# A change to a kernel

A Trainium2 kernel in Tile. Each change is traced through the code before it is run; then its result is given, and at the end why.

## The inputs

From the reference program:

~~~python
kernel_name = 'mk_perceiver_d2_seqx_r4_3895b4'
~~~

The reference program's inputs, by name, type and shape:

~~~text
x: float32 [64, 32, 256]
ctx_1024: float32 [64, 257, 256]
mask_SxS2_ik1: int32 [32, 257]
L0_xattn_Wq: float32 [256, 256]
L0_xattn_bq: float32 [256]
L0_xattn_Wk: float32 [256, 256]
L0_xattn_bk: float32 [256]
L0_xattn_Wv: float32 [256, 256]
L0_xattn_bv: float32 [256]
L0_attn_ln1_g: float32 [256]
L0_attn_ln1_b: float32 [256]
L0_attn_ln2_g: float32 [256]
L0_attn_ln2_b: float32 [256]
L0_attn_time_decay: float32 [256]
L0_attn_time_first: float32 [256]
L0_attn_tm_k: float32 [1, 1, 256]
L0_attn_tm_v: float32 [1, 1, 256]
L0_attn_tm_r: float32 [1, 1, 256]
L0_attn_Wk: float32 [256, 256]
L0_attn_Wv: float32 [256, 256]
L0_attn_Wr: float32 [256, 256]
L0_attn_Wo: float32 [256, 256]
L0_attn_cm_k: float32 [1, 1, 256]
L0_attn_cm_r: float32 [1, 1, 256]
L0_attn_Wck: float32 [1024, 256]
L0_attn_Wcr: float32 [256, 256]
L0_attn_Wcv: float32 [256, 1024]
L0_ffn_Wg: float32 [256, 8]
L0_ffn_We: float32 [8, 256, 256]
L0_ffn_be: float32 [8, 256]
L1_xattn_wq: float32 [256, 256]
L1_xattn_wk: float32 [128, 256]
L1_xattn_wv: float32 [128, 256]
L1_xattn_wo: float32 [256, 256]
L1_xattn_ln_gamma: float32 [256]
L1_xattn_ln_beta: float32 [256]
L1_attn_in_proj_w: float32 [1024, 256]
L1_attn_in_proj_b: float32 [1024]
L1_attn_conv_w: float32 [512, 1, 4]
L1_attn_conv_b: float32 [512]
L1_attn_x_proj_w: float32 [33, 512]
L1_attn_x_proj_b: float32 [33]
L1_attn_A_log: float32 [512, 16]
L1_attn_D: float32 [512]
L1_attn_out_proj_w: float32 [256, 512]
L1_attn_out_proj_b: float32 [256]
L1_attn_ln_gamma: float32 [256]
L1_attn_ln_beta: float32 [256]
L1_ffn_gate_w: float32 [8, 256]
L1_ffn_gate_b: float32 [8]
L1_ffn_rms_w: float32 [8]
L1_ffn_w1: float32 [8, 256, 512]
L1_ffn_b1: float32 [8, 512]
L1_ffn_w2: float32 [8, 512, 256]
L1_ffn_b2: float32 [8, 256]
~~~

## The kernel

This version passes the check below. Parts that the changes do not touch are left out, as marked.

~~~python
from contextlib import ExitStack
import concourse.bass as bass
import concourse.tile as tile
from concourse import mybir
from concourse.masks import make_identity
from concourse._compat import with_exitstack
F32 = mybir.dt.float32
BF16 = mybir.dt.bfloat16
I32 = mybir.dt.int32
AF = mybir.ActivationFunctionType
ALU = mybir.AluOpType
AX = mybir.AxisListType
P = 128
NB, T, S, D = 64, 32, 257, 256
NTOK = NB * T
NT = NTOK // P
NBLK = 4
BT = NTOK // NBLK
NEG = -1.0e9
BIG = -1.0e38
MAGIC = 12582912.0
LN_EPS = 1e-5
RMS_EPS = 1e-6
F32_EPS = 1.1920928955078125e-07
_CHAN = [
# ... lines 26 to 38 left out
NCHAN = _n
class Ctx:
    pass
def _consts(k):
    nc, c = k.nc, k.const
    k.ident = c.tile([P, P], F32, name="ident", tag="ident")
    make_identity(nc, k.ident)
    k.identb = c.tile([P, P], BF16, name="identb", tag="identb")
    nc.vector.tensor_copy(k.identb, k.ident)
    k.ones = c.tile([P, P], F32, name="ones", tag="ones")
    nc.gpsimd.memset(k.ones, 1.0)
    k.eps = {}
    for j, e in enumerate((LN_EPS, RMS_EPS, F32_EPS)):
        k.eps[e] = c.tile([P, 1], F32, name=f"eps{j}", tag=f"eps{j}")
        nc.gpsimd.memset(k.eps[e], e)
    k.bmask = c.tile([P, 4], F32, name="bmask", tag="bmask")
    nc.vector.tensor_reduce(k.bmask, k.ident.rearrange("p (j n) -> p j n", n=32), AX.X, ALU.add)
    k.chan = c.tile([P, NCHAN], F32, name="chan", tag="chan")
    nc.scalar.dma_start(k.chan, k.i["chan"])
def _chan(k, name, j=0):
    at = CHAN_AT[name] + j
    return k.chan[:, at : at + 1]
def _rsqrt(k, out, in_, scale, eps):
    n = in_.shape[0]
    k.nc.scalar.activation(out, in_, AF.Sqrt, bias=k.eps[eps][:n], scale=scale)
    k.nc.vector.reciprocal(out, out)
def _stats(k, tiles, tag):
    nc = k.nc
    mv = k.small.tile([P, 4, 2], F32, name="mv", tag=f"mv{tag}")
    for j, t in enumerate(tiles):
        st = k.small.tile([P, 6], F32, name="st", tag="st")
        nc.vector.bn_stats(st, t)
        nc.vector.bn_aggr(mv[:, j, :], st)
    rstd = k.small.tile([P, 4], F32, name="rstd", tag=f"rstd{tag}")
    _rsqrt(k, rstd, mv[:, :, 1], 1.0, LN_EPS)
    return mv, rstd
def _norm(k, out, x, mv, rstd, j):
    k.nc.vector.tensor_scalar(out, x, mv[:, j, 0:1], rstd[:, j : j + 1], ALU.subtract, ALU.mult)
def _to_channels(k, tiles, evac):
    for c in range(2):
        ps = k.psa.tile([P, BT], F32, name="tps", tag="a")
        for j, t in enumerate(tiles):
            k.nc.tensor.transpose(ps[:, j * P : (j + 1) * P], t[:, c * P : (c + 1) * P], k.ident)
        evac(c, ps)
def _load_w(k, pool, name, nk, n, eng=None):
    t = pool.tile([P, nk, n], F32, name=f"w_{name}", tag=f"w_{name}")
    (eng or k.nc.sync).dma_start(t, k.i[name].rearrange("(k p) n -> p k n", p=P))
    return t
def stage0(k):
    nc, i = k.nc, k.i
    with ExitStack() as es:
        w = es.enter_context(k.tc.tile_pool(name="w0", bufs=1))
        blk = es.enter_context(k.tc.tile_pool(name="blk0", bufs=2))
        ld = es.enter_context(k.tc.tile_pool(name="ld0", bufs=2))
        wk = es.enter_context(k.tc.tile_pool(name="wk0", bufs=2))
# ... lines 94 to 96 left out
        bv = w.tile([1, D], F32, name="bv", tag="bv")
        nc.scalar.dma_start(bv, i["L0_xattn_bv"])
        mask = w.tile([P, S], I32, name="mask", tag="mask")
        for j in range(4):
            nc.scalar.dma_start(mask[32 * j : 32 * j + 32, :], i["mask_SxS2_ik1"])
        off = w.tile([P, S], I32, name="off", tag="off")
        nc.vector.tensor_scalar(off, mask, 0.0, None, ALU.is_equal)
        neg = w.tile([P, S], F32, name="neg", tag="neg")
        nc.gpsimd.memset(neg, NEG)
        for b in range(NBLK):
# ... lines 107 to 109 left out
            for j in range(4):
                t = wk.tile([P, D], F32, name="xn", tag="xn", bufs=4)
                _norm(k, t, xs[j], mv, rstd, j)
                xn.append(t)
            xnT = blk.tile([P, 2, BT], F32, name="xnT", tag="xnT", bufs=1)
            _to_channels(k, xn, lambda c, ps: nc.scalar.copy(xnT[:, c, :], ps))
            qT = blk.tile([P, 2, BT], F32, name="qT", tag="qT", bufs=1)
            for o in range(2):
                ps = k.psa.tile([P, BT], F32, name="qps", tag="a")
# ... lines 119 to 121 left out
            qk = blk.tile([P, 2, BT], F32, name="qk", tag="qk")
            for d in range(2):
                ps = k.psa.tile([P, BT], F32, name="qkps", tag="a")
# ... lines 125 to 127 left out
            qb = k.small.tile([P, 4], F32, name="qb", tag="qb")
            ps = k.psb.tile([P, 4], F32, name="qbps", tag="b")
# ... lines 130 to 136 left out
            for j in range(4):
                g = 4 * b + j
                cT = ld.tile([P, 4, 2, S], F32, name="cT", tag="cT")
                nc.sync.dma_start(cT, i["ctxT"][g])
                cn = ld.tile([P, 4, 2, D], F32, name="cn", tag="cn")
                for e in range(4):
                    nc.sync.dma_start(cn[:, e], i["ctx"][4 * g + e, 0 : 2 * P, :].rearrange("(m p) d -> p m d", p=P))
                cl = ld.tile([4, D], F32, name="cl", tag="cl")
                nc.sync.dma_start(cl, i["ctx"][4 * g : 4 * g + 4, 2 * P, :])
                _quant_ctx(k, cn.rearrange("p e m d -> p (e m) d"), 8, P, k.cq[:, 8 * g : 8 * g + 8, :], k.cdq[:, 8 * g : 8 * g + 8], wk)
                sc = k.psa.tile([P, S], F32, name="sc", tag="a")
# ... lines 148 to 154 left out
                s = wk.tile([P, S], F32, name="s", tag="s")
                nc.vector.tensor_scalar(s, sc, qb[:, j : j + 1], None, ALU.add)
                nc.vector.copy_predicated(s, off, neg)
                nm = k.small.tile([P, 1], F32, name="nm", tag="nm")
                nc.vector.tensor_reduce(nm, s, AX.X, ALU.max, negate=True)
                sm = k.small.tile([P, 1], F32, name="sm", tag="sm")
                p = wk.tile([P, S], F32, name="p", tag="p")
                nc.scalar.activation(p, s, AF.Exp, bias=nm, accum_out=sm)
                rs = k.small.tile([P, 1], F32, name="rs", tag="rs")
                nc.vector.reciprocal(rs, sm)
                pl = k.small.tile([P, 4], F32, name="pl", tag="pl")
                nc.vector.tensor_scalar(pl, k.bmask, p[:, 2 * P : 2 * P + 1], None, ALU.mult)
                pt_ps = k.psb.tile([P, 3, P], F32, name="pt_ps", tag="b")
# ... lines 168 to 170 left out
                pt = wk.tile([P, 3, P], F32, name="pt", tag="pt")
                nc.scalar.copy(pt[:, 0:2, :], pt_ps[:, 0:2, :])
                nc.scalar.copy(pt[0:4, 2, :], pt_ps[0:4, 2, :])
                av_ps = k.psb.tile([P, D], F32, name="av_ps", tag="b")
# ... lines 175 to 179 left out
                av = wk.tile([P, D], F32, name="av", tag="av")
                nc.scalar.activation(av, av_ps, AF.Copy, scale=rs)
                avT_ps = k.psb.tile([P, 2, P], F32, name="avT_ps", tag="b")
                for c in range(2):
                    nc.tensor.transpose(avT_ps[:, c, :], av[:, c * P : (c + 1) * P], k.ident)
                avT = wk.tile([P, 2, P], F32, name="avT", tag="avT")
                nc.scalar.copy(avT, avT_ps)
                o_ps = k.psb.tile([P, D], F32, name="o_ps", tag="b")
# ... lines 188 to 191 left out
def _quant_ctx(k, src, nt, n, ints, dq, pool):
    nc = k.nc
    ss = k.small.tile([P, 8], F32, name="ss", tag="q_ss")
    for t in range(nt):
        junk = pool.tile([P, D], F32, name="junk", tag="junk", bufs=1)
        nc.scalar.activation(junk[:n], src[:, t, :], AF.Square, accum_out=ss[:n, t : t + 1])
    rr = k.small.tile([P, 8], F32, name="rr", tag="q_rr")
    _rsqrt(k, rr[:n, :nt], ss[:n, :nt], 1.0 / D, RMS_EPS)
    _quant_tail(k, src, nt, n, rr, ints, dq, pool)
def _quant_tail(k, src, nt, n, rr, ints, dq, pool):
    nc = k.nc
    am = k.small.tile([P, 8], F32, name="am", tag="q_am")
# ... lines 204 to 207 left out
    sc = k.small.tile([P, 8], F32, name="qsc", tag="q_sc")
# ... lines 209 to 211 left out
    r = pool.tile([P, nt, D], F32, name="r", tag="q_r", bufs=1)
# ... lines 213 to 215 left out
def _shift_mix(k, pool, hT, names):
    nc = k.nc
    d = pool.tile([P, 2, 16, T], F32, name="d", tag="u")
# ... lines 219 to 225 left out
    for n in names:
        o = pool.tile([P, 2, 16, T], F32, name="mix", tag="u")
# ... lines 228 to 231 left out
def stage1(k):
    nc, i = k.nc, k.i
    with ExitStack() as es:
        w = es.enter_context(k.tc.tile_pool(name="w1", bufs=1))
        u = es.enter_context(k.tc.tile_pool(name="u1", bufs=9))
        wk = es.enter_context(k.tc.tile_pool(name="wk1", bufs=1))
# ... lines 238 to 240 left out
        wdec = w.tile([P, 2], F32, name="wdec", tag="wdec")
# ... lines 242 to 244 left out
        wt = w.tile([P, 2, 16, T + 1], F32, name="wt", tag="wt")
# ... lines 246 to 248 left out
        def padded(name, fill):
            t = w.tile([P, 2, 16, T + 1], F32, name=name, tag=name)
            nc.gpsimd.memset(t, fill)
            return t
        hT, kp = padded("hT", 0.0), padded("kp", BIG)
        e1b, e2b, e2bv, vp = (padded(n, 0.0) for n in ("e1b", "e2b", "e2bv", "vp"))
        def seq(t):
            return t.rearrange("p c b t -> p (c b t)")
        def cur(t):
            return t[:, :, :, 1:].rearrange("p c b t -> p (c b) t")
        def prev(t):
            return t[:, :, :, 0:T].rearrange("p c b t -> p (c b) t")
        def flat(t):
            return t.rearrange("p c b t -> p (c b) t")
        def new(name="u"):
            return u.tile([P, 2, 16, T], F32, name=name, tag="u")
        def new_p(name):
            return u.tile([P, 2, 16, T + 1], F32, name=name, tag="u")
        def project(wname, xT, evac):
            for o in range(2):
                ps = k.psa.tile([P, BT], F32, name="prj", tag="a")
                for c in range(2):
                    nc.tensor.matmul(ps, wT[wname][:, c, o * P : (o + 1) * P], xT[:, c, :], start=c == 0, stop=c == 1)
                evac(o, ps)
        def norm_to(xs, scales, g, b):
            def evac(c, ps):
                nc.scalar.activation(
                    hT[:, c, :, 1:], ps.rearrange("p (b t) -> p b t", t=T), AF.Identity,
                    bias=_chan(k, b, c), scale=_chan(k, g, c),
                )
            hn = []
            for j in range(4):
                t = wk.tile([P, D], F32, name="hn", tag="hn", bufs=4)
                nc.vector.tensor_scalar(t, xs[j], scales[0][:, j, 0:1], scales[1][:, j : j + 1], ALU.subtract, ALU.mult)
                hn.append(t)
            _to_channels(k, hn, evac)
        for b in range(NBLK):
# ... lines 286 to 288 left out
            for j in range(4):
                t = wk.tile([P, D], F32, name="xn", tag="xn", bufs=6)
                _norm(k, t, xs[j], mv, rstd, j)
                xn.append(t)
            r2 = k.small.tile([P, 4], F32, name="r2", tag="r2")
            nc.vector.tensor_tensor(r2, rstd, rstd, ALU.mult)
# ... lines 295 to 299 left out
            def seqs(ps):
                return ps.rearrange("p (b t) -> p b t", t=T)
# ... lines 302 to 305 left out
            pp = new_p("pp")
            nc.vector.tensor_tensor_scan(seq(pp), seq(wt), seq(kp), BIG, ALU.add, ALU.max)
            t1 = new("t1")
            nc.vector.tensor_tensor(flat(t1), prev(pp), cur(wt), ALU.add)
            nc.vector.tensor_tensor(flat(t1), flat(t1), cur(pp), ALU.subtract)
            nc.scalar.activation(cur(e1b), flat(t1), AF.Exp)
            t2 = new("t2")
            nc.gpsimd.tensor_tensor(flat(t2), cur(kp), cur(pp), ALU.subtract)
            nc.scalar.activation(cur(e2b), flat(t2), AF.Exp)
            nc.gpsimd.tensor_tensor(cur(e2bv), cur(e2b), cur(vp), ALU.mult)
            aa, bb = new_p("aa"), new_p("bb")
            nc.vector.tensor_tensor_scan(seq(aa), seq(e1b), seq(e2bv), 0.0, ALU.mult, ALU.add)
            nc.vector.tensor_tensor_scan(seq(bb), seq(e1b), seq(e2b), 0.0, ALU.mult, ALU.add)
            p, e1, e2 = new("p"), new("e1"), new("e2")
            for c in range(2):
                uc = _chan(k, "L0_attn_time_first", c)
                nc.vector.scalar_tensor_tensor(p[:, c], kp[:, c, :, 1:], uc, pp[:, c, :, 0:T], ALU.add, ALU.max)
                nc.vector.scalar_tensor_tensor(e2[:, c], kp[:, c, :, 1:], uc, p[:, c], ALU.add, ALU.subtract)
            nc.gpsimd.tensor_tensor(flat(e1), prev(pp), flat(p), ALU.subtract)
            nc.scalar.activation(e2, e2, AF.Exp)
            nc.scalar.activation(e1, e1, AF.Exp)
            num, den = new("num"), new("den")
            nc.vector.tensor_tensor(flat(den), flat(e1), prev(bb), ALU.mult)
            nc.vector.tensor_tensor(flat(den), flat(den), flat(e2), ALU.add)
            nc.vector.reciprocal(flat(den), flat(den))
            nc.gpsimd.tensor_tensor(flat(e2), flat(e2), cur(vp), ALU.mult)
            nc.vector.tensor_tensor(flat(num), flat(e1), prev(aa), ALU.mult)
            nc.vector.tensor_tensor(flat(num), flat(num), flat(e2), ALU.add)
            nc.gpsimd.tensor_tensor(flat(sr), flat(sr), flat(den), ALU.mult)
            nc.vector.tensor_tensor(flat(num), flat(num), flat(sr), ALU.mult)
            rw = num.rearrange("p c b t -> p c (b t)")
            for j in range(4):
                ps = k.psb.tile([P, D], F32, name="wo", tag="b")
                for c in range(2):
                    nc.tensor.matmul(ps, rw[:, c, j * P : (j + 1) * P], wT["o"][:, c, :], start=c == 0, stop=c == 1)
                nc.vector.tensor_tensor(xn[j], ps, xn[j], ALU.add)
                nc.gpsimd.tensor_tensor(xs[j], xs[j], xn[j], ALU.add)
            mv2, rstd2 = _stats(k, xn, "1b")
            norm_to(xn, (mv2, rstd2), "L0_attn_ln2_g", "L0_attn_ln2_b")
            xk, xr = _shift_mix(k, u, hT, ["L0_attn_cm_k", "L0_attn_cm_r"])
            kk = wk.tile([P, 8, BT], F32, name="kk", tag="kk")
            for h in range(8):
                ps = k.psa.tile([P, BT], F32, name="ck", tag="a")
                for c in range(2):
                    nc.tensor.matmul(ps, wck[:, c, h * P : (h + 1) * P], xk[:, c, :], start=c == 0, stop=c == 1)
                nc.scalar.activation(kk[:, h, :], ps, AF.Relu)
                nc.gpsimd.tensor_tensor(kk[:, h, :], kk[:, h, :], kk[:, h, :], ALU.mult)
            for j in range(4):
                r = slice(j * P, (j + 1) * P)
                ps = k.psb.tile([P, D], F32, name="cr", tag="b")
                for c in range(2):
                    nc.tensor.matmul(ps, xr[:, c, r], wT["cr"][:, c, :], start=c == 0, stop=c == 1)
                sg = wk.tile([P, D], F32, name="sg", tag="sg", bufs=2)
                nc.scalar.activation(sg, ps, AF.Sigmoid)
                ps2 = k.psb.tile([P, D], F32, name="cv", tag="b")
                for h in range(8):
                    nc.tensor.matmul(ps2, kk[:, h, r], wcv[:, h, :], start=h == 0, stop=h == 7)
                nc.vector.tensor_tensor(sg, ps2, sg, ALU.mult)
                nc.gpsimd.tensor_tensor(xs[j], xs[j], sg, ALU.add)
def stage2(k):
    nc, i = k.nc, k.i
    E = 8
    with ExitStack() as es:
        w = es.enter_context(k.tc.tile_pool(name="w2", bufs=1))
        wk = es.enter_context(k.tc.tile_pool(name="wk2", bufs=2))
        wg = _load_w(k, w, "L0_ffn_Wg", 2, E)
        we = w.tile([P, 2, E, D], F32, name="we", tag="we")
        for c in range(2):
            nc.sync.dma_start(we[:, c], i["L0_ffn_We"][:, c * P : (c + 1) * P, :].rearrange("e p d -> p e d"))
        be = w.tile([E, D], F32, name="be", tag="be")
        nc.scalar.dma_start(be, i["L0_ffn_be"])
        before = w.tile([P, E, E], F32, name="before", tag="before")
        nc.gpsimd.memset(before, 0.0)
        for e in range(1, E):
            nc.gpsimd.memset(before[:, e, 0:e], 1.0)
        for b in range(NBLK):
            xs = k.x[4 * b : 4 * b + 4]
            mv, rstd = _stats(k, xs, "2")
            xn = []
            for j in range(4):
                t = wk.tile([P, D], F32, name="xn", tag="xn", bufs=8)
                _norm(k, t, xs[j], mv, rstd, j)
                xn.append(t)
            xT = wk.tile([P, 2, BT], F32, name="xT", tag="xT")
            _to_channels(k, xn, lambda c, ps: nc.scalar.copy(xT[:, c, :], ps))
            lg = k.psb.tile([P, 4, E], F32, name="lg", tag="b")
# ... lines 392 to 394 left out
            def rows(name):
                return k.small.tile([P, 4], F32, name=name, tag=name)
            def over(t):
                return t.unsqueeze(2).to_broadcast([P, 4, E])
            mx, sm = rows("mx"), rows("sm")
            pr = wk.tile([P, 4, E], F32, name="pr", tag="pr")
            nc.vector.tensor_reduce(mx, lg, AX.X, ALU.max)
            nc.vector.tensor_tensor(pr, lg, over(mx), ALU.subtract)
            nc.scalar.activation(pr, pr, AF.Exp)
            nc.vector.tensor_reduce(sm, pr, AX.X, ALU.add)
            nc.vector.reciprocal(sm, sm)
            nc.vector.tensor_tensor(pr, pr, over(sm), ALU.mult)
            mine = pr.unsqueeze(3).to_broadcast([P, 4, E, E])
            other = pr.unsqueeze(2).to_broadcast([P, 4, E, E])
            gt = wk.tile([P, 4, E, E], F32, name="gt", tag="gt")
            eq = wk.tile([P, 4, E, E], F32, name="eq", tag="eq")
            nc.vector.tensor_tensor(gt, other, mine, ALU.is_gt)
            nc.vector.tensor_tensor(eq, other, mine, ALU.is_equal)
            nc.vector.tensor_tensor(eq, eq, before.unsqueeze(1).to_broadcast([P, 4, E, E]), ALU.mult)
            nc.vector.tensor_tensor(gt, gt, eq, ALU.add)
            rank = wk.tile([P, 4, E], F32, name="rank", tag="rank")
            nc.vector.tensor_reduce(rank, gt, AX.X, ALU.add)
            nc.vector.tensor_scalar(rank, rank, 2.0, None, ALU.is_lt)
            nc.vector.tensor_tensor(pr, pr, rank, ALU.mult)
            nc.vector.tensor_reduce(sm, pr, AX.X, ALU.add)
            nc.vector.reciprocal(sm, sm)
            nc.vector.tensor_tensor(pr, pr, over(sm), ALU.mult)
            gT_ps = k.psb.tile([P, BT], F32, name="gT_ps", tag="b")
            for j in range(4):
                nc.tensor.transpose(gT_ps[0:E, j * P : (j + 1) * P], pr[:, j, :], k.ident)
            gT = wk.tile([E, BT], F32, name="gT", tag="gT")
            nc.scalar.copy(gT, gT_ps[0:E, :])
            for j in range(4):
                r = slice(j * P, (j + 1) * P)
                ps = k.psb.tile([P, D], F32, name="beps", tag="b")
                nc.tensor.matmul(ps, gT[:, r], be, start=True, stop=True)
                nc.vector.tensor_tensor(xs[j], ps, xs[j], ALU.add)
                for e in range(0, E, 2):
                    ps = k.psa.tile([P, 2, D], F32, name="weps", tag="a")
# ... lines 434 to 439 left out
def _weights_quant(k, w, wk):
# ... lines 441 to 443 left out
    for n in ("L1_xattn_wqT", "L1_xattn_wkvT", "L1_xattn_woT"):
        raw[n] = wk.tile([P, 2, D], F32, name=f"raw_{n}", tag="raw", bufs=3)
        nc.sync.dma_start(raw[n], i[n].rearrange("(k p) n -> p k n", p=P))
    sums = wk.tile([P, 4], F32, name="wsums", tag="wsums")
    for j, (_, n, lo, hi) in enumerate(parts):
        nc.vector.tensor_reduce(sums[:, j : j + 1], raw[n][:, :, lo:hi], AX.XY, ALU.add, apply_absolute_value=True)
    tot = k.psb.tile([P, 4], F32, name="wtot", tag="b")
    nc.tensor.matmul(tot, k.ones, sums, start=True, stop=True)
    mw = w.tile([P, 4], F32, name="mw", tag="mw")
    for j, (_, n, lo, hi) in enumerate(parts):
        nc.vector.tensor_scalar(mw[:, j : j + 1], tot[:, j : j + 1], 1.0 / ((hi - lo) * D), 1e-5, ALU.mult, ALU.max)
    sc = wk.tile([P, 4], F32, name="wsc", tag="wsc")
    nc.vector.reciprocal(sc, mw)
    wb = {n: w.tile([P, 2, D], BF16, name=f"b_{n}", tag=f"b_{n}") for n in raw}
    for j, (_, n, lo, hi) in enumerate(parts):
        r = wk.tile([P, 2, D], F32, name="wr", tag="wr")[:, :, 0 : hi - lo]
        nc.vector.tensor_scalar(r, raw[n][:, :, lo:hi], sc[:, j : j + 1], MAGIC, ALU.mult, ALU.add)
        nc.vector.tensor_scalar(r, r, MAGIC, 1.0, ALU.subtract, ALU.min)
        nc.vector.tensor_scalar(wb[n][:, :, lo:hi], r, -1.0, None, ALU.max)
    return wb["L1_xattn_wqT"], wb["L1_xattn_wkvT"], wb["L1_xattn_woT"], mw
def stage3(k):
    nc, i = k.nc, k.i
    with ExitStack() as es:
        w = es.enter_context(k.tc.tile_pool(name="w3", bufs=1))
        wk = es.enter_context(k.tc.tile_pool(name="wk3", bufs=2))
        wq, wkv, wo, mw = _weights_quant(k, w, wk)
        gamma = w.tile([P, D], F32, name="gamma", tag="gamma")
        beta = w.tile([P, D], F32, name="beta", tag="beta")
        nc.scalar.dma_start(gamma, i["L1_xattn_ln_gamma"].partition_broadcast(P))
        nc.scalar.dma_start(beta, i["L1_xattn_ln_beta"].partition_broadcast(P))
        half = w.tile([P, 2], F32, name="half", tag="half")
        nc.vector.tensor_reduce(half, k.ident.rearrange("p (i l d) -> p l i d", l=2, d=16), AX.XY, ALU.add)
        diag = w.tile([4, 4, 32], F32, name="diag", tag="diag")
        nc.vector.tensor_copy(diag, k.ident[0:4, 0:4].unsqueeze(2).to_broadcast([4, 4, 32]))
        pick = w.tile([NB, NB, 4], F32, name="pick", tag="pick")
        nc.vector.tensor_copy(pick, k.ident[0:NB, 0:NB].unsqueeze(2).to_broadcast([NB, NB, 4]))
        qsc = w.tile([P, 1], F32, name="qsc", tag="qsc")
        nc.vector.tensor_tensor(qsc, mw[:, 0:1], mw[:, 1:2], ALU.mult)
        nc.vector.tensor_scalar(qsc, qsc, 0.25, None, ALU.mult)
        last = w.tile([NB, 1, D], F32, name="last", tag="last")
        nc.sync.dma_start(last[:, 0, :], i["ctx"][:, 2 * P, :])
        lq = w.tile([NB, 1, D], BF16, name="lq", tag="lq")
        ldq = w.tile([NB, 1], F32, name="ldq", tag="ldq")
        _quant_ctx(k, last, 1, NB, lq, ldq, wk)
        lqT_ps = k.psb.tile([P, 2, NB], BF16, name="lqT_ps", tag="b")
        for c in range(2):
            nc.tensor.transpose(lqT_ps[:, c, :], lq[:, 0, c * P : (c + 1) * P], k.identb[0:NB, 0:NB])
        lqT = w.tile([P, 2, NB], BF16, name="lqT", tag="lqT")
        nc.scalar.copy(lqT, lqT_ps)
        lkv_ps = k.psb.tile([NB, D], F32, name="lkv_ps", tag="b")
        for c in range(2):
            nc.tensor.matmul(lkv_ps, lqT[:, c, :], wkv[:, c, :], start=c == 0, stop=c == 1)
        lkv = w.tile([NB, D], F32, name="lkv", tag="lkv")
        nc.vector.tensor_scalar(lkv, lkv_ps, ldq, None, ALU.mult)
        lkT_ps = k.psb.tile([P, NB], F32, name="lkT_ps", tag="b")
        nc.tensor.transpose(lkT_ps, lkv[:, 0:P], k.ident[0:NB, 0:NB])
        lkT = w.tile([P, NB], F32, name="lkT", tag="lkT")
        nc.scalar.copy(lkT, lkT_ps)
        for b in range(NBLK):
            xs = k.x[4 * b : 4 * b + 4]
            mv, rstd = _stats(k, xs, "3")
            xn = wk.tile([P, 4, D], F32, name="xn", tag="xn")
            for j in range(4):
                _norm(k, xn[:, j, :], xs[j], mv, rstd, j)
            rr = k.small.tile([P, 8], F32, name="rr", tag="q_rr")
# ... lines 509 to 511 left out
            xq = wk.tile([P, 4, D], BF16, name="xq", tag="xq")
            dq = k.small.tile([P, 4], F32, name="dq", tag="dq")
            _quant_tail(k, xn, 4, P, rr, xq, dq, wk)
            nc.vector.tensor_scalar(dq, dq, qsc, None, ALU.mult)
            o4 = wk.tile([P, 4, 4, 2, 2, 16], F32, name="o4", tag="o4")
            for j in range(4):
                g = 4 * b + j
                xqT_ps = k.psb.tile([P, 2, P], BF16, name="xqT_ps", tag="b")
                for c in range(2):
                    nc.tensor.transpose(xqT_ps[:, c, :], xq[:, j, c * P : (c + 1) * P], k.identb)
                xqT = wk.tile([P, 2, P], BF16, name="xqT", tag="xqT")
                nc.scalar.copy(xqT, xqT_ps)
                q_ps = k.psb.tile([P, D], F32, name="q_ps", tag="b")
                for c in range(2):
                    nc.tensor.matmul(q_ps, xqT[:, c, :], wq[:, c, :], start=c == 0, stop=c == 1)
                q = wk.tile([P, D], F32, name="q", tag="q")
                nc.vector.tensor_scalar(q, q_ps, dq[:, j : j + 1], None, ALU.mult)
                qT_ps = k.psb.tile([P, 2, 4, T], F32, name="qT_ps", tag="b")
                for h in range(2):
                    nc.tensor.transpose(qT_ps[:, h].rearrange("p e n -> p (e n)"), q[:, h * P : (h + 1) * P], k.ident)
                qm = wk.tile([P, 4, 2, 2, T], F32, name="qm", tag="qm")
                for l in range(2):
                    nc.vector.tensor_scalar(
                        qm[:, :, l].rearrange("p e g n -> p g e n"), qT_ps, half[:, l : l + 1], None, ALU.mult
                    )
                kT = wk.tile([P, 4, S], F32, name="kT", tag="kT")
                kv = wk.tile([P, 4, 2, D], F32, name="kv", tag="kv")
                for e in range(4):
                    cqT_ps = k.psb.tile([P, 2, 2, P], BF16, name="cqT_ps", tag="b")
# ... lines 541 to 543 left out
                    cqT = wk.tile([P, 2, 2, P], BF16, name="cqT", tag="cqT")
                    nc.scalar.copy(cqT, cqT_ps)
                    for m in range(2):
                        kv_ps = k.psb.tile([P, D], F32, name="kv_ps", tag="b")
                        for c in range(2):
                            nc.tensor.matmul(kv_ps, cqT[:, c, m, :], wkv[:, c, :], start=c == 0, stop=c == 1)
                        at = 8 * g + 2 * e + m
                        nc.scalar.activation(kv[:, e, m, :], kv_ps, AF.Copy, scale=k.cdq[:, at : at + 1])
                    kT_ps = k.psb.tile([P, 2, P], F32, name="kT_ps", tag="b")
                    for m in range(2):
                        nc.tensor.transpose(kT_ps[:, m, :], kv[:, e, m, 0:P], k.ident)
                    nc.vector.tensor_copy(kT[:, e, 0 : 2 * P], kT_ps.rearrange("p m n -> p (m n)"))
                nc.gpsimd.tensor_copy(kT[:, :, 2 * P], lkT[:, 4 * g : 4 * g + 4])
                vl_ps = k.psb.tile([4, 4, P], F32, name="vl_ps", tag="b")
                for e in range(4):
                    nc.tensor.matmul(vl_ps[:, e, :], pick[:, 4 * g + e, :], lkv[:, P : 2 * P], start=True, stop=True)
                vl = wk.tile([4, 4, P], F32, name="vl", tag="vl")
                nc.vector.tensor_tensor(
                    vl, vl_ps, diag.rearrange("i j c -> i (j c)").unsqueeze(1).to_broadcast([4, 4, P]), ALU.mult
                )
                for e in range(4):
                    p = wk.tile([P, 4, S], F32, name="p", tag="p")
                    nm = k.small.tile([P, 4], F32, name="nm", tag="nm3")
                    sm = k.small.tile([P, 4], F32, name="sm", tag="sm3")
                    for h in range(4):
                        r = slice(32 * h, 32 * h + 32)
                        sc = k.psa.tile([P, S], F32, name="sc", tag="a")
                        nc.tensor.matmul(sc, qm[r, e].rearrange("p l g n -> p (l g n)"), kT[r, e, :], start=True, stop=True)
                        nc.vector.tensor_reduce(nm[:, h : h + 1], sc, AX.X, ALU.max, negate=True)
                        nc.scalar.activation(p[:, h, :], sc, AF.Exp, bias=nm[:, h : h + 1], accum_out=sm[:, h : h + 1])
                    rs = k.small.tile([P, 4], F32, name="rs", tag="rs3")
                    nc.vector.reciprocal(rs, sm)
                    nc.vector.tensor_scalar(rs, rs, mw[:, 2:3], None, ALU.mult)
                    pt = wk.tile([P, 2, 4, P], F32, name="pt", tag="pt")
                    for m in range(2):
                        pt_ps = k.psa.tile([P, 4, P], F32, name="pt_ps", tag="a")
# ... lines 580 to 582 left out
                    pl_ps = k.psb.tile([4, P], F32, name="pl_ps", tag="b")
                    nc.tensor.transpose(pl_ps, p[:, :, 2 * P], k.ident)
                    pl = wk.tile([4, P], F32, name="pl", tag="pl")
                    nc.scalar.copy(pl, pl_ps)
                    o_ps = k.psb.tile([P, 4, 2, 16], F32, name="o_ps", tag="b")
# ... lines 588 to 596 left out
                    for l in range(2):
                        for gg in range(2):
                            r = slice(32 * (2 * l + gg), 32 * (2 * l + gg) + 32)
                            nc.vector.tensor_tensor(
                                o4[32 * e : 32 * e + 32, j, :, l, gg, :], o_ps[r, :, l, :],
                                rs[r, :].unsqueeze(2).to_broadcast([32, 4, 16]), ALU.mult,
                            )
            ot = [o4[:, j].rearrange("p i l g d -> p (i l g d)") for j in range(4)]
            mv, rstd = _stats(k, ot, "3b")
            y = wk.tile([P, 4, D], F32, name="y", tag="xn")
            for j in range(4):
                _norm(k, y[:, j, :], ot[j], mv, rstd, j)
            nc.gpsimd.tensor_tensor(y, y, gamma.unsqueeze(1).to_broadcast([P, 4, D]), ALU.mult)
            nc.gpsimd.tensor_tensor(y, y, beta.unsqueeze(1).to_broadcast([P, 4, D]), ALU.add)
            yq = wk.tile([P, 4, D], BF16, name="yq", tag="xq")
            dy = k.small.tile([P, 4], F32, name="dy", tag="dq")
            _quant_ctx(k, y, 4, P, yq, dy, wk)
            nc.vector.tensor_scalar(dy, dy, mw[:, 3:4], None, ALU.mult)
            for j in range(4):
                yqT_ps = k.psb.tile([P, 2, P], BF16, name="yqT_ps", tag="b")
                for c in range(2):
                    nc.tensor.transpose(yqT_ps[:, c, :], yq[:, j, c * P : (c + 1) * P], k.identb)
                yqT = wk.tile([P, 2, P], BF16, name="yqT", tag="xqT")
                nc.scalar.copy(yqT, yqT_ps)
                ps = k.psb.tile([P, D], F32, name="wo_ps", tag="b")
# ... lines 622 to 624 left out
def stage4(k):
    nc, i = k.nc, k.i
    N, C = 16, 4
    with ExitStack() as es:
        w = es.enter_context(k.tc.tile_pool(name="w4", bufs=1))
        wk = es.enter_context(k.tc.tile_pool(name="wk4", bufs=2))
        dram = es.enter_context(k.tc.tile_pool(name="dram4", bufs=2, space=bass.MemoryType.DRAM))
        win = _load_w(k, w, "L1_attn_in_projT", 2, 4 * D)
        wx = _load_w(k, w, "L1_attn_x_projT", C, 2 * N + 1)
        wout = _load_w(k, w, "L1_attn_out_projT", C, D)
        bx = w.tile([2 * N + 1, 1], F32, name="bx", tag="bx")
        nc.scalar.dma_start(bx, i["L1_attn_x_proj_b"])
        bout = w.tile([1, D], F32, name="bout", tag="bout")
        nc.scalar.dma_start(bout, i["L1_attn_out_proj_b"])
        gamma = w.tile([P, D], F32, name="gamma", tag="gamma")
        beta = w.tile([P, D], F32, name="beta", tag="beta")
        nc.scalar.dma_start(gamma, i["L1_attn_ln_gamma"].partition_broadcast(P))
        nc.scalar.dma_start(beta, i["L1_attn_ln_beta"].partition_broadcast(P))
        A = w.tile([P, C, N], F32, name="A", tag="A")
        nc.scalar.dma_start(A, i["L1_attn_A_log"].rearrange("(c p) n -> p c n", p=P))
        nc.scalar.activation(A, A, AF.Exp)
        nc.vector.tensor_scalar(A, A, -1.0, None, ALU.mult)
        dA = []
        for n in range(2):
            t = w.tile([P, C, 16, T], F32, name=f"dA{n}", tag=f"dA{n}")
            nc.gpsimd.memset(t[:, :, :, 0:1], 0.0)
            dA.append(t)
        xpad = w.tile([P, C, 16, T + 3], F32, name="xpad", tag="xpad")
        nc.gpsimd.memset(xpad[:, :, :, 0:3], 0.0)
        for b in range(NBLK):
            xs = k.x[4 * b : 4 * b + 4]
            mv, rstd = _stats(k, xs, "4")
            xn = []
            for j in range(4):
                t = wk.tile([P, D], F32, name="xn", tag="xn", bufs=6)
                _norm(k, t, xs[j], mv, rstd, j)
                xn.append(t)
            xT = wk.tile([P, 2, BT], F32, name="xT", tag="xT", bufs=1)
            _to_channels(k, xn, lambda c, ps: nc.scalar.copy(xT[:, c, :], ps))
            zs = wk.tile([P, C, BT], F32, name="zs", tag="zs", bufs=1)
            for o in range(8):
                ps = k.psa.tile([P, BT], F32, name="inps", tag="a")
                for c in range(2):
                    nc.tensor.matmul(ps, win[:, c, o * P : (o + 1) * P], xT[:, c, :], start=c == 0, stop=c == 1)
                bias = _chan(k, "L1_attn_in_proj_b", o)
                if o < C:
                    nc.scalar.activation(
                        xpad[:, o, :, 3:], ps.rearrange("p (b t) -> p b t", t=T), AF.Identity, bias=bias
                    )
                else:
                    nc.scalar.activation(zs[:, o - C, :], ps, AF.Silu, bias=bias)
            xc = wk.tile([P, C, 16, T], F32, name="xc", tag="xc")
            for c in range(C):
# ... lines 678 to 684 left out
            nc.scalar.activation(xc, xc, AF.Silu)
            xcf = xc.rearrange("p c b t -> p c (b t)")
            ssm_ps = k.psb.tile([2 * N + 1, BT], F32, name="ssm_ps", tag="b")
            for c in range(C):
                nc.tensor.matmul(ssm_ps, wx[:, c, :], xcf[:, c, :], start=c == 0, stop=c == C - 1)
            ssm = wk.tile([2 * N + 1, BT], F32, name="ssm", tag="ssm", bufs=1)
            nc.scalar.activation(ssm, ssm_ps, AF.Identity, bias=bx)
            dt = ssm[2 * N : 2 * N + 1, :]
            sp = wk.tile([2 * N + 1, 4, BT], F32, name="sp", tag="sp", bufs=1)
            e_, u_, r_, l_ = (sp[2 * N : 2 * N + 1, q, :] for q in range(4))
            nc.scalar.activation(e_, dt, AF.Abs)
            nc.scalar.activation(e_, e_, AF.Exp, scale=-1.0)
            nc.vector.tensor_scalar(u_, e_, 1.0, None, ALU.add)
            nc.scalar.activation(l_, u_, AF.Ln)
            nc.vector.reciprocal(r_, u_)
            nc.vector.scalar_tensor_tensor(e_, u_, 1.0, e_, ALU.subtract, ALU.subtract)
            nc.vector.tensor_tensor(e_, e_, r_, ALU.mult)
            nc.vector.tensor_tensor(l_, l_, e_, ALU.subtract)
            nc.vector.scalar_tensor_tensor(dt, dt, 0.0, l_, ALU.max, ALU.add)
            rows = dram.tile([2 * N + 1, BT], F32, name="rows", tag="rows")
            nc.scalar.dma_start(rows, ssm)
            dtb = wk.tile([P, BT], F32, name="dtb", tag="dtb")
            nc.sync.dma_start(dtb, rows[2 * N, :].partition_broadcast(P))
            dtx = wk.tile([P, C, BT], F32, name="dtx", tag="dtx", bufs=1)
            nc.vector.tensor_tensor(dtx, xcf, dtb.unsqueeze(1).to_broadcast([P, C, BT]), ALU.mult)
            y = wk.tile([P, C, BT], F32, name="y", tag="y")
            for c in range(C):
                nc.scalar.activation(y[:, c, :], xcf[:, c, :], AF.Copy, scale=_chan(k, "L1_attn_D", c))
            dt3 = dtb.rearrange("p (b t) -> p b t", t=T)
            bc_rows = rows[0 : 2 * N, :].rearrange("(two n) t -> n two t", two=2)
            for n in range(N):
                bc = wk.tile([P, 2, BT], F32, name="bc", tag="bc", bufs=3)
                nc.sync.dma_start(bc, bc_rows[n].partition_broadcast(P))
                da = dA[n % 2]
                for c in range(C):
                    nc.scalar.activation(da[:, c, :, 1:], dt3[:, :, 1:], AF.Exp, scale=A[:, c, n : n + 1])
                h = wk.tile([P, C, BT], F32, name="h", tag="h", bufs=3)
                nc.gpsimd.tensor_tensor(h, dtx, bc[:, 0:1, :].to_broadcast([P, C, BT]), ALU.mult)
                hf = h.rearrange("p c t -> p (c t)")
                nc.vector.tensor_tensor_scan(hf, da.rearrange("p c b t -> p (c b t)"), hf, 0.0, ALU.mult, ALU.add)
                nc.vector.tensor_tensor(h, h, bc[:, 1:2, :].to_broadcast([P, C, BT]), ALU.mult)
                nc.gpsimd.tensor_tensor(y[:, 0:2], y[:, 0:2], h[:, 0:2], ALU.add)
                nc.vector.tensor_tensor(y[:, 2:4], y[:, 2:4], h[:, 2:4], ALU.add)
            nc.vector.tensor_tensor(y, y, zs, ALU.mult)
            for j in range(4):
                ps = k.psb.tile([P, D], F32, name="outps", tag="b")
# ... lines 731 to 735 left out
            for j in range(4):
                _norm(k, xn[j], xn[j], mv, rstd, j)
                nc.gpsimd.tensor_tensor(xn[j], xn[j], gamma, ALU.mult)
                nc.gpsimd.tensor_tensor(xs[j], xs[j], beta, ALU.add)
                nc.gpsimd.tensor_tensor(xs[j], xs[j], xn[j], ALU.add)
def stage5(k, out):
    nc, i = k.nc, k.i
    E, H = 8, 32
    with ExitStack() as es:
        w = es.enter_context(k.tc.tile_pool(name="w5", bufs=1))
        wk = es.enter_context(k.tc.tile_pool(name="wk5", bufs=2))
        wg = _load_w(k, w, "L1_ffn_gate_wT", 2, E)
        bg = w.tile([1, E], F32, name="bg", tag="bg")
        nc.scalar.dma_start(bg, i["L1_ffn_gate_b"])
        rms = w.tile([P, E], F32, name="rms", tag="rms")
        nc.scalar.dma_start(rms, i["L1_ffn_rms_w"].partition_broadcast(P))
        b2 = w.tile([E, D], F32, name="b2", tag="b2")
        nc.scalar.dma_start(b2, i["L1_ffn_b2"])
        w1 = w.tile([P, 2, H, P], F32, name="w1", tag="w1")
        w2 = w.tile([P, H, D], F32, name="w2", tag="w2")
        w1d = i["L1_ffn_w1"].rearrange("e (c p) h -> c p e h", p=P)
        w2d = i["L1_ffn_w2"].rearrange("e (q p) d -> e p q d", p=P)
        for e in range(E):
            for c in range(2):
                nc.sync.dma_start(w1[:, c, 4 * e : 4 * e + 4, :].rearrange("p q h -> p (q h)"), w1d[c, :, e, :])
            nc.sync.dma_start(w2[:, 4 * e : 4 * e + 4, :], w2d[e])
        for b in range(NBLK):
            xs = k.x[4 * b : 4 * b + 4]
            mv, rstd = _stats(k, xs, "5")
            xn = []
            for j in range(4):
                t = wk.tile([P, D], F32, name="xn", tag="xn", bufs=4)
                _norm(k, t, xs[j], mv, rstd, j)
                xn.append(t)
            xT = wk.tile([P, 2, BT], F32, name="xT", tag="xT")
            _to_channels(k, xn, lambda c, ps: nc.scalar.copy(xT[:, c, :], ps))
            lg_ps = k.psa.tile([P, 4, E], F32, name="lg_ps", tag="a")
# ... lines 773 to 776 left out
            def rows(name):
                return k.small.tile([P, 4], F32, name=name, tag=name)
            def over(t):
                return t.unsqueeze(2).to_broadcast([P, 4, E])
            lg = wk.tile([P, 4, E], F32, name="lg", tag="lg")
            sq = wk.tile([P, 4, E], F32, name="sq", tag="sq")
            nc.vector.tensor_copy(lg, lg_ps)
            nc.vector.tensor_tensor(sq, lg, lg, ALU.mult)
            ms, mx, gt, gn = rows("ms"), rows("mx"), rows("gt"), rows("gn")
            nc.vector.tensor_reduce(ms, sq, AX.X, ALU.add)
            _rsqrt(k, ms, ms, 1.0 / E, F32_EPS)
            nc.vector.tensor_tensor(lg, lg, over(ms), ALU.mult)
            nc.vector.tensor_tensor(lg, lg, rms.unsqueeze(1).to_broadcast([P, 4, E]), ALU.mult)
            nc.vector.tensor_reduce(mx, lg, AX.X, ALU.max)
            nc.vector.tensor_tensor(lg, lg, over(mx), ALU.subtract)
            nc.scalar.activation(lg, lg, AF.Exp, scale=2.0)
            nc.vector.tensor_reduce(gt, lg, AX.X, ALU.add)
            nc.vector.reciprocal(gt, gt)
            nc.vector.tensor_scalar(gn, gt, 1e-6, None, ALU.add)
            nc.vector.reciprocal(gn, gn)
            nc.vector.tensor_tensor(gt, gt, gn, ALU.mult)
            acc = []
            for j in range(4):
                ps = k.psb.tile([P, D], F32, name="acc", tag="b")
                nc.tensor.matmul(ps, k.ones[0:E, :], b2, start=True, stop=False)
                acc.append(ps)
            def up(h):
                ps = k.psa.tile([P, BT], F32, name="up", tag="a")
                for c in range(2):
                    nc.tensor.matmul(ps, w1[:, c, h, :], xT[:, c, :], start=c == 0, stop=c == 1)
                t = wk.tile([P, BT], F32, name="hid", tag="hid", bufs=4)
                nc.scalar.activation(t, ps, AF.Gelu, bias=_chan(k, "L1_ffn_b1", h))
                return t
            def down(h, t):
                for j in range(4):
                    nc.tensor.matmul(acc[j], t[:, j * P : (j + 1) * P], w2[:, h, :], start=False, stop=h == H - 1)
            ahead = [up(0), up(1)]
            for h in range(H):
                if h + 2 < H:
                    ahead.append(up(h + 2))
                down(h, ahead.pop(0))
            for j in range(4):
                o = wk.tile([P, D], F32, name="o", tag="o", bufs=4)
                nc.vector.scalar_tensor_tensor(o, acc[j], gt[:, j : j + 1], xs[j], ALU.mult, ALU.add)
                nc.sync.dma_start(out[(4 * b + j) * P : (4 * b + j + 1) * P, :], o)
@with_exitstack
def perceiver_kernel(ctx: ExitStack, tc: tile.TileContext, i: dict, out: bass.AP):
# ... lines 824 to 826 left out
    k.const = ctx.enter_context(tc.tile_pool(name="const", bufs=1))
    k.small = ctx.enter_context(tc.tile_pool(name="small", bufs=3))
    k.psa = ctx.enter_context(tc.tile_pool(name="psa", bufs=4, space=bass.MemoryType.PSUM))
    k.psb = ctx.enter_context(tc.tile_pool(name="psb", bufs=4, space=bass.MemoryType.PSUM))
    xpool = ctx.enter_context(tc.tile_pool(name="x", bufs=1))
    k.x = []
    for t in range(NT):
        xt = xpool.tile([P, D], F32, name=f"x{t}", tag=f"x{t}")
        nc.sync.dma_start(xt, i["x"][t * P : (t + 1) * P, :])
        k.x.append(xt)
    _consts(k)
    with tc.tile_pool(name="cq", bufs=1) as cqp:
        k.cq = cqp.tile([P, 8 * NT, D], BF16, name="cq", tag="cq")
        k.cdq = cqp.tile([P, 8 * NT], F32, name="cdq", tag="cdq")
# ... lines 841 to 846 left out
def _layouts(inputs):
# ... lines 848 to 851 left out
    o = {
# ... lines 853 to 858 left out
        "L0_xattn_WvT": a["L0_xattn_Wv"].T,
        "L0_xattn_bv": a["L0_xattn_bv"][None, :],
    }
    for n in ("Wg", "We", "be"):
# ... lines 863 to 868 left out
    for n in ("in_proj", "x_proj", "out_proj"):
        o[f"L1_attn_{n}T"] = a[f"L1_attn_{n}_w"].T
    o["L1_attn_x_proj_b"] = a["L1_attn_x_proj_b"][:, None]
    o["L1_attn_out_proj_b"] = a["L1_attn_out_proj_b"][None, :]
    o["L1_ffn_gate_wT"] = a["L1_ffn_gate_w"].T
    o["L1_ffn_gate_b"] = a["L1_ffn_gate_b"][None, :]
    for n in ("rms_w", "w1", "w2", "b2"):
        o[f"L1_ffn_{n}"] = a[f"L1_ffn_{n}"]
# ... lines 877 to 882 left out
def kernel(**inputs):
# ... lines 884 to 887 left out
    for name, a in _layouts(inputs).items():
        arrays[f"in_{name}_dram"] = a
        args[name] = nc.dram_tensor(f"in_{name}_dram", a.shape, mybir.dt.from_np(a.dtype), kind="ExternalInput").ap()
    out = nc.dram_tensor("out_0_dram", (NTOK, D), F32, kind="ExternalOutput").ap()
# ... lines 892 to 896 left out
~~~

## The check

Each version is built for the chip and then run in the instruction-level simulator with its race detector on. The run must end, and the outputs must be finite and agree with the reference within bounds. A version can fail by a data race, a semaphore race, a deadlock, NaN or inf, wrong values, a read of memory that it has not written, or a refusal by the build. The simulator fills memory that was never written with NaN and refuses most reads of bytes that still belong to an earlier tile. Tile gives a tile its slot at its first write; tiles of one tag take their slots in the order in which the code first writes them, while other ready work may be reordered; a deadlock over slots is found when the kernel is built.

## Change 1, to the kernel above

~~~diff
--- before.py
+++ after.py
@@ -632,8 +632,10 @@
         win = _load_w(k, w, "L1_attn_in_projT", 2, 4 * D)
         wx = _load_w(k, w, "L1_attn_x_projT", C, 2 * N + 1)
         wout = _load_w(k, w, "L1_attn_out_projT", C, D)
-        bx = w.tile([2 * N + 1, 1], F32, name="bx", tag="bx")
-        nc.scalar.dma_start(bx, i["L1_attn_x_proj_b"])
+        bx = w.tile([2 * N, 1], F32, name="bx", tag="bx")
+        nc.scalar.dma_start(bx, i["L1_attn_x_proj_b"][0 : 2 * N, :])
+        bdt = w.tile([P, 1], F32, name="bdt", tag="bdt")
+        nc.scalar.dma_start(bdt, i["L1_attn_x_proj_b"][2 * N, :].partition_broadcast(P))
         bout = w.tile([1, D], F32, name="bout", tag="bout")
         nc.scalar.dma_start(bout, i["L1_attn_out_proj_b"])
         gamma = w.tile([P, D], F32, name="gamma", tag="gamma")
@@ -643,12 +645,9 @@
         A = w.tile([P, C, N], F32, name="A", tag="A")
         nc.scalar.dma_start(A, i["L1_attn_A_log"].rearrange("(c p) n -> p c n", p=P))
         nc.scalar.activation(A, A, AF.Exp)
-        nc.vector.tensor_scalar(A, A, -1.0, None, ALU.mult)
-        dA = []
-        for n in range(2):
-            t = w.tile([P, C, 16, T], F32, name=f"dA{n}", tag=f"dA{n}")
-            nc.gpsimd.memset(t[:, :, :, 0:1], 0.0)
-            dA.append(t)
+        nc.vector.tensor_scalar(A, A, -1.0, -1e-30, ALU.mult, ALU.min)
+        wdt = w.tile([P, C, P], F32, name="wdt", tag="wdt")
+        nc.vector.tensor_copy(wdt, wx[:, :, 2 * N : 2 * N + 1].to_broadcast([P, C, P]))
         xpad = w.tile([P, C, 16, T + 3], F32, name="xpad", tag="xpad")
         nc.gpsimd.memset(xpad[:, :, :, 0:3], 0.0)
         for b in range(NBLK):
@@ -656,14 +655,14 @@
             mv, rstd = _stats(k, xs, "4")
             xn = []
             for j in range(4):
-                t = wk.tile([P, D], F32, name="xn", tag="xn", bufs=6)
+                t = wk.tile([P, D], F32, name="xn", tag="xn", bufs=8)
                 _norm(k, t, xs[j], mv, rstd, j)
                 xn.append(t)
             xT = wk.tile([P, 2, BT], F32, name="xT", tag="xT", bufs=1)
             _to_channels(k, xn, lambda c, ps: nc.scalar.copy(xT[:, c, :], ps))
-            zs = wk.tile([P, C, BT], F32, name="zs", tag="zs", bufs=1)
+            zs = wk.tile([P, C, BT], F32, name="zs", tag="zs")
             for o in range(8):
-                ps = k.psa.tile([P, BT], F32, name="inps", tag="a")
+                ps = k.psb.tile([P, BT], F32, name="inps", tag="b")
                 for c in range(2):
                     nc.tensor.matmul(ps, win[:, c, o * P : (o + 1) * P], xT[:, c, :], start=c == 0, stop=c == 1)
                 bias = _chan(k, "L1_attn_in_proj_b", o)
@@ -684,47 +683,48 @@
                     )
             nc.scalar.activation(xc, xc, AF.Silu)
             xcf = xc.rearrange("p c b t -> p c (b t)")
-            ssm_ps = k.psb.tile([2 * N + 1, BT], F32, name="ssm_ps", tag="b")
+            ssm_ps = k.psb.tile([2 * N, BT], F32, name="ssm_ps", tag="b")
             for c in range(C):
-                nc.tensor.matmul(ssm_ps, wx[:, c, :], xcf[:, c, :], start=c == 0, stop=c == C - 1)
-            ssm = wk.tile([2 * N + 1, BT], F32, name="ssm", tag="ssm", bufs=1)
+                nc.tensor.matmul(ssm_ps, wx[:, c, 0 : 2 * N], xcf[:, c, :], start=c == 0, stop=c == C - 1)
+            ssm = wk.tile([2 * N, BT], F32, name="ssm", tag="ssm", bufs=1)
             nc.scalar.activation(ssm, ssm_ps, AF.Identity, bias=bx)
-            dt = ssm[2 * N : 2 * N + 1, :]
-            sp = wk.tile([2 * N + 1, 4, BT], F32, name="sp", tag="sp", bufs=1)
-            e_, u_, r_, l_ = (sp[2 * N : 2 * N + 1, q, :] for q in range(4))
-            nc.scalar.activation(e_, dt, AF.Abs)
+            rows = dram.tile([2 * N, BT], F32, name="rows", tag="rows")
+            nc.sync.dma_start(rows, ssm)
+            dt_ps = k.psb.tile([P, BT], F32, name="dt_ps", tag="b")
+            for c in range(C):
+                nc.tensor.matmul(dt_ps, wdt[:, c, :], xcf[:, c, :], start=c == 0, stop=c == C - 1)
+            dt = wk.tile([P, BT], F32, name="dt", tag="dt")
+            sp = wk.tile([P, 4, BT], F32, name="sp", tag="sp", bufs=1)
+            e_, u_, r_, l_ = (sp[:, q, :] for q in range(4))
+            nc.scalar.activation(dt, dt_ps, AF.Identity, bias=bdt)
+            nc.scalar.activation(e_, dt_ps, AF.Abs, bias=bdt)
             nc.scalar.activation(e_, e_, AF.Exp, scale=-1.0)
             nc.vector.tensor_scalar(u_, e_, 1.0, None, ALU.add)
             nc.scalar.activation(l_, u_, AF.Ln)
-            nc.vector.reciprocal(r_, u_)
+            nc.scalar.activation(r_, l_, AF.Exp, scale=-1.0)
             nc.vector.scalar_tensor_tensor(e_, u_, 1.0, e_, ALU.subtract, ALU.subtract)
             nc.vector.tensor_tensor(e_, e_, r_, ALU.mult)
             nc.vector.tensor_tensor(l_, l_, e_, ALU.subtract)
             nc.vector.scalar_tensor_tensor(dt, dt, 0.0, l_, ALU.max, ALU.add)
-            rows = dram.tile([2 * N + 1, BT], F32, name="rows", tag="rows")
-            nc.scalar.dma_start(rows, ssm)
-            dtb = wk.tile([P, BT], F32, name="dtb", tag="dtb")
-            nc.sync.dma_start(dtb, rows[2 * N, :].partition_broadcast(P))
-            dtx = wk.tile([P, C, BT], F32, name="dtx", tag="dtx", bufs=1)
-            nc.vector.tensor_tensor(dtx, xcf, dtb.unsqueeze(1).to_broadcast([P, C, BT]), ALU.mult)
+            dtx = wk.tile([P, C, BT], F32, name="dtx", tag="dtx")
+            nc.vector.tensor_tensor(dtx, xcf, dt.unsqueeze(1).to_broadcast([P, C, BT]), ALU.mult)
+            nc.vector.memset(dt.rearrange("p (b t) -> p b t", t=T)[:, :, 0:1], -BIG)
             y = wk.tile([P, C, BT], F32, name="y", tag="y")
             for c in range(C):
                 nc.scalar.activation(y[:, c, :], xcf[:, c, :], AF.Copy, scale=_chan(k, "L1_attn_D", c))
-            dt3 = dtb.rearrange("p (b t) -> p b t", t=T)
-            bc_rows = rows[0 : 2 * N, :].rearrange("(two n) t -> n two t", two=2)
+            bc_rows = rows.rearrange("(two n) t -> n two t", two=2)
             for n in range(N):
                 bc = wk.tile([P, 2, BT], F32, name="bc", tag="bc", bufs=3)
                 nc.sync.dma_start(bc, bc_rows[n].partition_broadcast(P))
-                da = dA[n % 2]
+                g = wk.tile([P, C, BT], F32, name="g", tag="g")
+                nc.gpsimd.tensor_tensor(g, dtx, bc[:, 0:1, :].to_broadcast([P, C, BT]), ALU.mult)
+                hc = wk.tile([P, C, BT], F32, name="hc", tag="hc")
                 for c in range(C):
-                    nc.scalar.activation(da[:, c, :, 1:], dt3[:, :, 1:], AF.Exp, scale=A[:, c, n : n + 1])
-                h = wk.tile([P, C, BT], F32, name="h", tag="h", bufs=3)
-                nc.gpsimd.tensor_tensor(h, dtx, bc[:, 0:1, :].to_broadcast([P, C, BT]), ALU.mult)
-                hf = h.rearrange("p c t -> p (c t)")
-                nc.vector.tensor_tensor_scan(hf, da.rearrange("p c b t -> p (c b t)"), hf, 0.0, ALU.mult, ALU.add)
-                nc.vector.tensor_tensor(h, h, bc[:, 1:2, :].to_broadcast([P, C, BT]), ALU.mult)
-                nc.gpsimd.tensor_tensor(y[:, 0:2], y[:, 0:2], h[:, 0:2], ALU.add)
-                nc.vector.tensor_tensor(y[:, 2:4], y[:, 2:4], h[:, 2:4], ALU.add)
+                    h = k.psa.tile([P, BT], F32, name="h", tag="a")
+                    nc.scalar.activation(h, dt, AF.Exp, scale=A[:, c, n : n + 1])
+                    nc.vector.tensor_tensor_scan(h, h, g[:, c, :], 0.0, ALU.mult, ALU.add)
+                    nc.vector.tensor_tensor(hc[:, c, :], h, bc[:, 1, :], ALU.mult)
+                nc.gpsimd.tensor_tensor(y, y, hc, ALU.add)
             nc.vector.tensor_tensor(y, y, zs, ALU.mult)
             for j in range(4):
                 ps = k.psb.tile([P, D], F32, name="outps", tag="b")
~~~

### Trace

1. The hunks, in order.
 - Weights: `bx` shrinks from [33,1] to [32,1]. New `bdt` [128,1] is filled by a broadcast DMA from row 32 of `L1_attn_x_proj_b`.
 - `A`: the second op becomes `min -1e-30`. The two `dA` tiles and their memsets go. New `wdt` [P,4,128] is copied from column 32 of `wx`.
 - Rings: `xn` bufs 6 to 8, `zs` bufs 1 to 2, `inps` from psa tag "a" to psb tag "b".
 - Projection: `ssm_ps`, `ssm` and `rows` lose row 32. `rows` is stored on the sync queue. New `dt_ps` (tag "b") and `dt` [P,BT]; `sp` now spans all 128 partitions; the reciprocal becomes Exp of minus Ln.
 - `dtb` goes, `dtx` gets 2 bufs, and a memset puts `-BIG` at every t=0 of `dt`.
 - State loop: `g` and `hc` in SBUF; `h` per channel group in psa tag "a"; a single gpsimd add into `y`.
 - Lines 678-684 and 731-735 (the convolution and the output tail), and much of perceiver_kernel, are left out.

2. Bias operands. `i["L1_attn_x_proj_b"]` is built by `[:, None]`, so it is [33,1]. The slice `[0 : 2 * N, :]` is [32,1], matching `bx`. `[2 * N, :]` is [1], and `partition_broadcast(P)` makes it [128,1], matching `bdt`. Both DMAs write the whole tile before use, and both tags are distinct in a bufs=1 pool.

3. `wdt`. Source `wx[:, :, 32:33]` is [P,4,1], broadcast along the last dimension to [P,4,128]. The first writer of `wx` is the `_load_w` DMA, issued earlier, so the read has a tracked producer. As stationary operand `wdt[:, c, :]` is [128 K, 128 M] with equal columns, so every output partition m gets sum over k of wx[k,c,32]·xcf[k,c,t]. That is the former row 32, replicated on 128 partitions. `start=c == 0`, `stop=c == 3` form one group over one 2 KiB bank (512 fp32).

4. `ssm`. `wx[:, c, 0 : 2 * N]` gives 32 columns, `ssm_ps` is [32,512], and `bx` is [32,1]. `nc.sync.dma_start(rows, ssm)` copies [32,512] to [32,512]. `rows.rearrange("(two n) t -> n two t", two=2)` gives n=16, two=2: index 0 is row n and index 1 is row 16+n, as the former slice `rows[0 : 2 * N, :]` did. Can the reads on the same sync queue overtake the store? The Trainium skill says that queue order does not order two DMAs and that a wait on the full completion count is required. `rows` is a pool tile, so its write-to-read dependency is tracked and a semaphore wait is generated.

5. Softplus on 128 partitions. `dt = dt_ps + bdt` and `e_ = |dt_ps + bdt|` are both ACT reads of PSUM with a [P,1] fp32 bias. Then e_=exp(-|x|), u=1+e, l=ln u. `r_` becomes exp(-l) = 1/u to small relative error. It only scales `(u-1)-e`, a rounding residue near 1e-7, so an Exp error of about 1e-5 vanishes. `l_` is read by ACT for `r_` before the vector engine rewrites it in `tensor_tensor(l_, l_, e_, subtract)`. That write also needs `e_` after its multiply by `r_`, so it follows the ACT read through data as well. The end value max(dt,0)+l is unchanged.

6. Does the memset of `dt` spoil `dtx`? `dtx = xcf * dt` stands before `nc.vector.memset(..., -BIG)`. The write-after-read on `dt` is tracked, so `dtx` takes the true softplus at t=0. `BIG` is -1.0e38, so the value written is +1.0e38. The view [P,16,1] covers t=0 of the 16 sequences. After it only the Exp reads `dt`. With bufs=2, block 2 reuses block 0's slot and its Identity activation rewrites all 512 elements.

7. The reset by exp. At t=0 the argument is 1e38·A. `A = min(-exp(A_log), -1e-30)`, so the product is at most -1e8, and Exp gives 0. Where A is below about -3.4, the product passes fp32's range and becomes -inf inside the activation. Does this become a NaN? The Trainium skill's ScalarE page gives exp(-Inf) = 0 as measured, with the special case taken after the affine. Neither 0·inf nor inf-inf can arise, because bias is finite, A is nonzero and dt is finite. No inf is stored: `h` receives 0. For t>0 the argument is A·dt as before.

8. Scan per channel group. c=0, n=0: `h` [P,512] = exp values; the scan does state = h·state + g from 0.0. At t=0 of each of the 16 sequences h=0, so state = g and the carry is cut. The old single scan over 4·512 had the same zeros between groups, so splitting at c changes nothing. A middle trip, n=7, c=2, uses `A[:, 2, 7:8]` and `g[:, 2, :]`; the last, n=15, c=3, stays in range.

9. Operand rules for `h`. ACT writes fp32 to PSUM, a legal 4-byte write. The scan reads `h` (PSUM) and `g` (SBUF), one PSUM input, which fits the skill's limit of at most one PSUM tensor input per VectorE instruction. Output over in0 is element for element in place; each result depends on its own and earlier inputs, so overwriting position t after reading it harms nothing. `hc` multiplies `h` (PSUM) with `bc[:, 1, :]` (SBUF). Gpsimd touches only `g`, `dtx`, `bc`, `y`, `hc`, all SBUF. All operands start at partition 0, so no quadrant question arises.

10. PSUM slots. psa has 4 slots and psb 4, one bank each, 8 in total. `h` trips: n=0 takes a0..a3, and n=1, c=0 takes a0 after its `hc` multiply. ACT and DVE meet in a bank only through tracked dependencies. The next block's `tps` transposes into tag "a" wait for the last `h` tiles, whose last access is DVE's `hc` multiply. Stale written bits from matmuls do not matter: ACT and DVE writes ignore them, and the later transposes overwrite. Tag "b" order per block is 8 `inps`, `ssm_ps`, `dt_ps`, then `outps`: each of the first ten is freed by ACT without needing a later "b" tile.

11. Can the two tags cross into a cycle? `outps` of block b needs `y`, which needs all 64 `h` tiles of block b; these need `rows` and `dt`, from earlier "b" tiles. Block b+1's "b" tiles come after block b's `outps` in code order. Nothing in block b waits on block b+1. SBUF rings: `g`, `hc`, `dtx`, `dt`, `zs` have 2 slots; `sp`, `ssm`, `xT` have 1, and each is released inside its own block. `xn` holds 4 live of 8. No cycle follows.

12. Space. Removed per partition: dA 16384, old h 24576. Added: wdt 2048, xn 2048, zs 8192, dtx 8192, g and hc 32768; net +12288, the small `bdt` apart. Printed stage-4 pools come to about 27 KB for `w` and 137216 bytes for `wk`, about 164 KB. `x` adds 16384 and the constants and small tiles a few KB, giving under 190 KB against about 208 KiB. The `cq` tile (65536) cannot have been live in the passing stage 4: about 152 KB + 16 KB + 64 KB would already exceed the limit. The convolution's temporaries are unseen, but over 20 KB remains.

13. Names and sum. `dtb`, `dt3`, `da`, `dA` have no remaining printed reader. `y` gets `hc` over all four groups in one gpsimd add, the same sum as the two halves before; `y` is first written by the four Copy activations.

14. Weighing. No printed line yields a fault. The riskiest new access is the Exp of 1e38·A into PSUM followed by the in-place scan. It is closed by `ALU.mult, ALU.min` keeping A negative, by exp(-Inf)=0, and by one PSUM input per vector instruction. The residue of doubt is in the simulator's handling of the overflowed product and in unseen lines. The forecast is a pass.

Verdict before the run: it passes the check (chance of passing: 85 in 100).

### Result

The version produced NaN or inf.

~~~text
NonfiniteError: dt.float32@dt_9675_set:[[512, 128], [1, 512]]_scaled_and_biased has 2048 nonfinite elements, 3.125%
~~~

## Trying a fix

The message counts 2048 nonfinite elements in a 128 by 512 `scaled_and_biased`. That is 3.125%, or 16 in each of 128 partitions: exactly the t=0 columns that the memset sets to `-BIG`, 1e38. `nc.scalar.activation(h, dt, AF.Exp, scale=A[:, c, n : n + 1])` multiplies them by `A`, and any entry below about -3.4 takes the product past fp32's 3.4e38. Step 7 saw this -inf and trusted exp(-Inf) = 0, but the check rejects the product before the Exp. The added memset line set it off. A repair that keeps the reset by Exp must keep the product finite and still far below Exp's underflow for every `A` down to the clamp of -1e-30. The memset value supplies both.

~~~diff
--- before.py
+++ after.py
@@ -709,5 +709,5 @@
             dtx = wk.tile([P, C, BT], F32, name="dtx", tag="dtx")
             nc.vector.tensor_tensor(dtx, xcf, dt.unsqueeze(1).to_broadcast([P, C, BT]), ALU.mult)
-            nc.vector.memset(dt.rearrange("p (b t) -> p b t", t=T)[:, :, 0:1], -BIG)
+            nc.vector.memset(dt.rearrange("p (b t) -> p b t", t=T)[:, :, 0:1], 1.0e34)
             y = wk.tile([P, C, BT], F32, name="y", tag="y")
             for c in range(C):
~~~

With 1e34 the product is at most -1e4 at the clamp, so Exp still gives 0, and it stays finite for every `A` above about -3.4e4. The values of `A` are inputs that are not printed, but likely far smaller. No tile, slot or dependency changes, so space and order stay as built. What remains is a second fault in the later loop that this stop hid, such as the in-place scan in PSUM; a pass is expected. Chance of passing: 92 in 100.

The patched version produced NaN or inf.

~~~text
NonfiniteError: dt.float32@dt_9675_set:[[512, 128], [1, 512]]_scaled_and_biased has 2048 nonfinite elements, 3.125%
~~~

### A second try, on top of the first

The message is unchanged, so the first patch fell short: 2048 of 65536 elements, 16 per partition, fits the t=0 columns of `dt`, now 1e34, and the rest of `dt` is ordinary softplus. A product with `A` beyond 3.4e38 then needs entries of `A` below about -3.4e4. `A` is minus the Exp of the unprinted input `L1_attn_A_log`, so such entries are likely, and the first forecast was wrong to call them far smaller. The line at fault is still the added memset: a huge `dt` leans on a range of `A` that nothing printed bounds. A repair can cut the carry at t=0 without that product. Zeroing the t=0 columns of `h` after the Exp does so for any `A`; a third constant would be another guess.

~~~diff
--- before.py
+++ after.py
@@ -709,5 +709,4 @@
             dtx = wk.tile([P, C, BT], F32, name="dtx", tag="dtx")
             nc.vector.tensor_tensor(dtx, xcf, dt.unsqueeze(1).to_broadcast([P, C, BT]), ALU.mult)
-            nc.vector.memset(dt.rearrange("p (b t) -> p b t", t=T)[:, :, 0:1], 1.0e34)
             y = wk.tile([P, C, BT], F32, name="y", tag="y")
             for c in range(C):
@@ -723,4 +722,5 @@
                     h = k.psa.tile([P, BT], F32, name="h", tag="a")
                     nc.scalar.activation(h, dt, AF.Exp, scale=A[:, c, n : n + 1])
+                    nc.vector.memset(h.rearrange("p (b t) -> p b t", t=T)[:, :, 0:1], 0.0)
                     nc.vector.tensor_tensor_scan(h, h, g[:, c, :], 0.0, ALU.mult, ALU.add)
                     nc.vector.tensor_tensor(hc[:, c, :], h, bc[:, 1, :], ALU.mult)
~~~

Every element of `dt` is now the softplus that `dtx` also uses, so its product with `A` is of the size the passing kernel formed at t>0. The scan meets the same zeros at the same columns as with `dA`. The new memset writes fp32 into PSUM, is ordered between Exp and scan by tracked dependencies, and takes no slot or space. A second fault in the unexecuted rest, or a cause other than the size of `A`, remains possible. Chance of passing: 88 in 100.

The patched version passed the check.

The pass shows that the carry can be cut at t=0 by a written zero in `h`, with the inputs of the check; the zero itself does not depend on `A`. The patched version was not run on a chip. It cures the fault, adds one vector memset per `h` tile and gives up the change's reset by Exp. The clamp `-1e-30` now serves no reset. Try 1's "The memset value supplies both" is false, since its run overflowed too. The values of `A` were guessed there, and no run prints them. That `A` is so large is inferred: 16 nonfinite elements in each partition at 1e34 mean that all 128 entries of one `A[:, c, n : n + 1]` lie below about -3.4e4. That they are the t=0 columns is read from the count, and the pass without the large `dt` bears it out.

## Why change 1 failed

The rule is the check's own: a nonfinite `scale*in` before Exp fails the version even where Exp would map it to 0. The kernel before the change formed no such product: zeros stood at t=0 of `dA`, and Exp read only `dt3[:, :, 1:]`. On a chip (not run), the Trainium skill's ScalarE page gives measured exp(-Inf) = 0 after the affine, so only the checker objects.

The trace in hindsight. Step 7 went wrong. It computed the overflow correctly and then closed it with exp(-Inf) = 0 and "No inf is stored". That answers what the chip returns, whereas the runs show that the check also covers the scaled input on the way. Step 14 repeated the same closing.

The printed code showed the exposure. 1.0e38 leaves a factor of only about 3.4, while `A` comes from `AF.Exp` of `A_log` and the clamp bounds it on the side near zero only. The first try left the side away from zero open too: at 1e34 it still rested on an unprinted range of `A`. The patched version needs only that `A` times the ordinary `dt` stays finite, as the kernel before the change did for t>0.

The space sum of step 12 adds up, `bdt` apart: 53248 added less 40960 removed is 12288.

To carry over. When a change replaces a written zero by Exp of a huge constant times a data-dependent scale, bound the product on both sides: finite at the largest scale, and far enough below zero at the smallest. Where no such bound is known, write the zero. A benign exp(-Inf) on the chip does not satisfy a checker that tests the scaled input.
